# A change to a kernel

A Trainium2 kernel in raw Bass. Each change is traced through the code before it is run; then its result is given, and at the end why.

## The inputs

The reference program's inputs, by name, type and shape:

~~~text
x: float32 [64, 32, 256]
ctx_1024: float32 [64, 257, 256]
mask_Bx1xSxS2_bf0: bool [64, 1, 32, 257]
L0_xattn_q_w: float32 [256, 256]
L0_xattn_q_b: float32 [256]
L0_xattn_k_w: float32 [256, 256]
L0_xattn_k_b: float32 [256]
L0_xattn_v_w: float32 [256, 256]
L0_xattn_v_b: float32 [256]
L0_xattn_o_w: float32 [256, 256]
L0_xattn_o_b: float32 [256]
L0_attn_Wq: float32 [256, 256]
L0_attn_bq: float32 [256]
L0_attn_Wk: float32 [256, 256]
L0_attn_bk: float32 [256]
L0_attn_Wv: float32 [256, 256]
L0_attn_bv: float32 [256]
L0_attn_Wo: float32 [256, 256]
L0_attn_bo: float32 [256]
L0_ffn_weight: float8_e4m3fn [256, 256]
L0_ffn_weight_scale: float32 []
L0_ffn_bias: float32 [256]
L1_xattn_w_q: float32 [256, 256]
L1_xattn_b_q: float32 [256]
L1_xattn_w_k: float32 [256, 256]
L1_xattn_b_k: float32 [256]
L1_xattn_w_v: float32 [256, 256]
L1_xattn_b_v: float32 [256]
L1_xattn_w_o: float32 [256, 256]
L1_xattn_b_o: float32 [256]
L1_attn_gate_w1: float32 [256, 64]
L1_attn_gate_b1: float32 [64]
L1_attn_gate_w2: float32 [64, 32]
L1_attn_gate_b2: float32 [32]
L1_attn_U_w: float32 [256, 32]
L1_attn_V_w: float32 [256, 32]
L1_attn_conv_w: float32 [256, 3]
L1_attn_out_w: float32 [32, 256]
L1_attn_out_b: float32 [256]
L1_ffn_router_w: float32 [256, 8]
L1_ffn_router_b: float32 [8]
L1_ffn_sw1: float32 [256, 512]
L1_ffn_sb1: float32 [512]
L1_ffn_sw2: float32 [512, 256]
L1_ffn_sb2: float32 [256]
L1_ffn_rw1: float32 [8, 256, 512]
L1_ffn_rb1: float32 [8, 512]
L1_ffn_rw2: float32 [8, 512, 256]
L1_ffn_rb2: float32 [8, 256]
~~~

## The kernel

This version passes the check below. Parts that the changes do not touch are left out, as marked.

~~~python
from contextlib import ExitStack
import numpy as np
import concourse.bass as bass
from concourse import mybir
F32 = mybir.dt.float32
F32R = mybir.dt.float32r
BF16 = mybir.dt.bfloat16
I32 = mybir.dt.int32
U8 = mybir.dt.uint8
FP8 = mybir.dt.float8e4
ALU = mybir.AluOpType
ACT = mybir.ActivationFunctionType
AX = mybir.AxisListType
B, S, D = 64, 32, 256
SK = 257
SP = SK + SK % 2
P = 128
NT = B * S // P
BT = P // S
H, DH = 16, 16
G = H // BT
L = BT
LAST = 32 + 2 * G
KC = D // P
U = 4
R, GH = 32, 64
E, HID = 8, 512
HM = HID // P
TG = 4
TOP = 2
SLOTS = (TOP * B * S + E * (P - 1)) // P
SB = 4
EPS = 1e-5
MASKED = -1e30
CAUSAL = -1e9
def build(nc, a):
    with ExitStack() as ctx:
        def sb(name, shape, dt=F32):
            return ctx.enter_context(nc.sbuf_tensor(name, shape, dt))
        def sem(name):
            return ctx.enter_context(nc.semaphore(name))
        x1_weights = ctx.enter_context(ExitStack())
        def x1_sb(name, shape, dt=F32):
            return x1_weights.enter_context(nc.sbuf_tensor(name, shape, dt, side="right"))
        class Scratch(ExitStack):
            def __call__(self, name, shape, dt=F32):
                return self.enter_context(nc.sbuf_tensor(name, shape, dt))
        psum = ctx.enter_context(nc.psum_tensor("psum", [P, 8, 512], F32))
# ... lines 49 to 52 left out
        ident = sb("ident", [P, P])
# ... lines 54 to 70 left out
        def link(dve, ins, n=1):
            ins.then_inc(chain, 1)
            chained[0] += 1
            dve.wait_ge(chain, chained[0])
# ... lines 75 to 89 left out
        def dve_rstd(dve, n):
            dve.wait_ge(sqrt_ready, layers.index(n) + 1)
            r, s = ln_rstd[:, :], ln_tmp[:, 1, :]
            link(dve, nc.vector.reciprocal(r, ln_tmp[:, 0, :]))
            link(dve, nc.vector.scalar_tensor_tensor(out=s, in0=ln_mv[:, :, 1], scalar=eps[:, 0:1], in1=r,
                                                     op0=ALU.add, op1=ALU.mult))
            link(dve, nc.vector.tensor_tensor(s, s, r, ALU.mult))
            link(dve, nc.vector.tensor_scalar(s, s, -0.5, 1.5, ALU.mult, ALU.add))
            ins = nc.vector.tensor_tensor(r, r, s, ALU.mult)
            ins.then_inc(rstd_ready, 1)
            dve.wait_ge(rstd_ready, layers.index(n) + 1)
        def dve_normalise(t, out):
            return nc.vector.tensor_scalar(out, x[:, t, :], ln_mv[:, t, 0:1], ln_rstd[:, bass.ds(t, 1)],
                                           ALU.subtract, ALU.mult)
# ... lines 104 to 112 left out
        sm = {s: sem(f"small_{s}") for s in (
            "norm_ready", "xT_done", "xT_ready", "biased", "qk_done", "v_done", "v_ready", "rope_parts", "rope_ready", "qkT_done",
            "kbd_ready", "qT_ready", "scores_done", "max_ready", "shifted", "exp_ready", "sum_ready", "rinv_ready", "p_scaled",
            "pT_ready", "pv_done", "heads_ready", "oT_done", "oT_ready", "out_done", "x_biased", "x_updated", "stats_ready")}
# ... lines 117 to 126 left out
        def bank(u, k):
            return psum[:, 2 * u + k, :]
# ... lines 129 to 295 left out
                    nc.vector.tensor_tensor(qk, bank(u, 1), c.b_qk[:], ALU.add).then_inc(sm["biased"], 1)
# ... lines 297 to 308 left out
                    nc.vector.tensor_tensor(qk, cs3, sn3, ALU.add).then_inc(sm["rope_ready"], 1)
# ... lines 310 to 327 left out
                    nc.vector.tensor_reduce(top, sc, AX.X, ALU.max).then_inc(sm["max_ready"], 1)
# ... lines 329 to 380 left out
        ROUNDS = NT // U
# ... lines 382 to 503 left out
        J = BT * G
# ... lines 505 to 570 left out
        ORDER = [(0, "k0", 1, 0), (1, "k1", 1, 0), (2, "plT", 1, -1), (3, "v", 1, 0),
# ... lines 572 to 574 left out
        PIECES = len(ORDER)
        LEAD = 13
        HJ = J // 2
        STACK = 2 * 32 + HJ
        def kv_bank(n):
            return psum[:, n % 2, :]
        def place(kind, b=0):
            return next(n for n, (_, k, bb, _) in enumerate(ORDER) if (k, bb) == (kind, b))
        def kv_count(n, t):
            return PIECES // 2 * (t + 1) + n // 2 - (LEAD // 2 - n % 2)
        def kv_free(eng, n, t):
            eng.wait_ge(x1[f"kv{n % 2}_free"], kv_count(n, t))
        def kv_done(eng, n, t):
            eng.wait_ge(x1[f"kv{n % 2}_done"], kv_count(n, t))
        def kv_taken(eng, n, t):
            eng.wait_ge(x1[f"kv{n % 2}_free"], kv_count(n, t) + 1)
# ... lines 591 to 601 left out
        def parts(v, w):
            return ((v[0], w[0]), (v[0], w[1]), (v[1], w[0]))
# ... lines 604 to 737 left out
            def tile(t, par, before, own, after):
                there = {-1: before, 0: own, 1: after}
                for s in range(J):
                    if after:
                        if s in (3, 4):
                            context_high(act, t + 1, 1 - par, s - 3)
                        if s == 7:
                            mask(act, t + 1, 1 - par)
                        if s == 11:
                            hold(act, x1["qbd_ready"], 2 * (t + 1))
                            if not before:
                                act.wait_ge(x1["q_swapped"], NT // U)
                            queries_high(act, t + 1)
                    if own:
                        act.wait_ge(x1["max_ready"], J * t + s + 1)
                        nc.scalar.activation(x1_p[:, s, :], psum[:, 2 + s % 2, 0:SK], ACT.Exp, bias=x1_nmax[:, s:s + 1],
                                             accum_out=x1_sum[:, s:s + 1]).then_inc(x1["exp_ready"], 1)
                    for n, (at, _, _, whose) in enumerate(ORDER):
                        if at == s and there[whose]:
                            take(n, t)
# ... lines 758 to 805 left out
            def tile(t, par, before, own, after):
                there = {-1: before, 0: own, 1: after}
                for s in range(J):
                    if own:
                        dve.wait_ge(x1["scores_done"], J * t + s + 1)
                        nc.vector.tensor_reduce(x1_nmax[:, s:s + 1], psum[:, 2 + s % 2, 0:SK], AX.X, ALU.max,
                                                negate=True).then_inc(x1["max_ready"], 1)
                    if before if s < 2 else own:
                        dve.wait_ge(x1["pT_done"], J * t + s - 1)
                        if s >= 4 or before:
                            dve.wait_ge(x1["pv_done"], J * t + s - 3)
                        nc.vector.tensor_copy(x1_pT[:, s % 2, :, :].rearrange("p c n -> p (c n)"),
                                              psum[:, 4 + s % 2, 0:D]).then_inc(x1["pT_ready"], 1)
                    for n, (at, _, _, whose) in enumerate(ORDER):
                        if at == s - 1 and there[whose]:
                            take(n, t)
                    if s == 0 and own:
                        take(place("vl"), t - 1)
                    if s == 3 and before:
                        dve.wait_ge(x1["exp_ready"], J * t)
                        inverse(1, 2 * t - 1)
                    if s == 4 and before:
                        heads(1, 2 * t - 1)
                    if s == 11 and own:
                        dve.wait_ge(x1["exp_ready"], J * t + HJ)
                        inverse(0, 2 * t)
                    if s == 12 and own:
                        heads(0, 2 * t)
                    if s == 15 and before:
                        n = place("out")
                        hold(dve, x1[f"kv{n % 2}_free"], kv_count(n, t) + 1)
                        nc.vector.bn_stats(bn_out[:, bass.ds(t - 1, 1), :].rearrange("p o c -> p (o c)"),
                                           x[:, bass.ds(t - 1, 1), :].rearrange("p o c -> p (o c)")).then_inc(x1["stats_ready"], 1)
# ... lines 839 to 874 left out
            def tile(t, par, before, own, after):
                if after:
                    if before:
                        pool.wait_ge(x1["scores_done"], J * t)
                    x1_context(pool, t + 1, 1 - par)
                if own:
                    if before:
                        pool.wait_ge(x1["last_done"], 2 * t)
                    kv_taken(pool, place("vl"), t - 1)
                    shape = [STACK, 2, G, 64]
                    for h in range(2):
                        ins = nc.gpsimd.tensor_tensor(
                            x1_vlbd[:, h].rearrange("p (b g) d -> p b g d", b=2),
                            x1_vls[:, h * D:(h + 1) * D].rearrange("p (g d) -> p g d", g=G).unsqueeze(1).broadcast_to(shape),
                            row_pick[:].rearrange("p (b g) -> p b g", b=2).unsqueeze(3).broadcast_to(shape), ALU.mult)
                    ins.then_inc(x1["vlbd_ready"], 1)
                if after:
                    queries(t + 1)
                    for h in range(2):
                        pool.wait_ge(x1["scores_done"], J * t + HJ * (h + 1))
                        spread(t + 1, h)
# ... lines 896 to 908 left out
        def turned(u):
            return psum[:, 5 + 2 * (u // 2), (u % 2) * D:(u % 2 + 1) * D]
# ... lines 911 to 948 left out
            def turn(i):
                for u in range(U):
                    pe.wait_ge(mx["norm_ready"], U * i + u + 1)
                    for k in range(KC):
                        mm = nc.tensor.transpose(turned(u)[:, k * P:(k + 1) * P], sm_xn[:, u, k * P:(k + 1) * P], ident[:])
                    mm.then_inc(mx["xT_done"], 1)
# ... lines 955 to 1002 left out
        me_rb = sb("me_rb", [P, E])
        me_before = sb("me_before", [P, E, E])
        me = {s: sem(f"moe1_{s}") for s in (
            "weights_loaded", "experts_loaded", "lT_done", "lT_ready", "logits_done", "logits_read", "exp_ready", "sel_ready", "counted",
            "slots_ready", "expert_ready", "rows_written", "stored", "mixed")}
        used = {"norm_ready": "norm_ready", "xT_done": "qT_done", "xT_ready": "qT_ready", "up_done": "exponent_ready", "h_ready": "magic_ready", "down_done": "out_done", "acc_ready": "x_updated", "x_biased": "x_biased", "s_biased": "scaled", "s_h_ready": "q_ready", "s_up_done": "amax_ready", "hT_done": "added", "hT_ready": "stats_ready"}
        me.update({s: f8[was] for s, was in used.items()})
        later = {"sT_done": "xT_done", "sT_ready": "xT_ready", "y_done": "out_done", "y_ready": "x_updated"}
        me.update({s: mx[was] for s, was in later.items()})
        def ready(eng, name, n):
            eng.wait_ge(me[name], (NT if name in used or name in later else 0) + n)
        row_loaded = [sem(f"moe1_row_loaded{u}") for u in range(SB)]
        y_stored = [sem(f"moe1_y_stored{u}") for u in range(SB)]
        y_gathered = [sem(f"moe1_y_gathered{gr}") for gr in range(NT // TG)]
        me_rows = nc.dram_tensor("moe1_rows", (SLOTS * P, D), F32).ap()
        me_outs = nc.dram_tensor("moe1_outs", (SLOTS * P, D), F32).ap()
        NG = NT // TG
        PAIRS = U // 2
        def turned_tokens(i, v):
            return psum[:, PAIRS * (i % 2) + v, :]
        def logits():
            return psum[:, 7, 0:NT * E].rearrange("p (t e) -> p t e", t=NT)
        def counts(k):
            return psum[:, 6, k * NT * E:(k + 1) * NT * E]
        def moe_prep_vector(dve):
            dve.wait_ge(me["weights_loaded"], 16 * 11)
            dve_rstd(dve, "moe1")
            for t in range(NT):
                dve_normalise(t, me_xn[:, t, :]).then_inc(me["norm_ready"], 1)
        def moe_prep_tensor(pe):
            pe.wait_ge(me["weights_loaded"], 16 * 11)
            def turn(i):
                for v in range(PAIRS):
                    for n in range(2):
                        t = U * i + 2 * v + n
                        ready(pe, "norm_ready", t + 1)
                        for k in range(KC):
                            mm = nc.tensor.transpose(turned_tokens(i, v)[:, (n * KC + k) * P:(n * KC + k + 1) * P],
                                                     me_xn[:, t, k * P:(k + 1) * P], ident[:])
                    mm.then_inc(me["xT_done"], 1)
            turn(0)
            for i in range(NG):
                if i + 1 < NG:
                    turn(i + 1)
                ready(pe, "xT_ready", PAIRS * (i + 1))
                if i >= 2:
                    pe.wait_ge(me["lT_ready"], i - 1)
                for k in range(KC):
                    mm = nc.tensor.matmul(psum[0:E, 4 + i % 2, :], me_rw[:, k, :], me_xT[:, k, i * U * P:(i + 1) * U * P],
                                          start=(k == 0), stop=(k == KC - 1))
                mm.then_inc(me["lT_done"], 1)
            pe.wait_ge(me["lT_ready"], NG)
            for t in range(NT):
                mm = nc.tensor.transpose(psum[:, 7, t * E:(t + 1) * E], me_lT[:, t * P:(t + 1) * P], ident[0:E, 0:E])
            mm.then_inc(me["logits_done"], 1)
        def moe_prep_scalar(act):
            act_sqrt(act, "moe1")
            def turn(i):
                for v in range(PAIRS):
                    n = PAIRS * i + v
                    ready(act, "xT_done", n + 1)
                    nc.scalar.activation(me_xT[:, :, n * 2 * P:(n + 1) * 2 * P].rearrange("p k (u s) -> p k u s", u=2),
                                         turned_tokens(i, v).rearrange("p (u k s) -> p k u s", u=2, k=KC),
                                         ACT.Copy).then_inc(me["xT_ready"], 1)
            turn(0)
            for i in range(NG):
                if i + 1 < NG:
                    turn(i + 1)
                act.wait_ge(me["lT_done"], i + 1)
                nc.scalar.activation(me_lT[:, i * U * P:(i + 1) * U * P], psum[0:E, 4 + i % 2, :], ACT.Copy).then_inc(me["lT_ready"], 1)
            act.wait_ge(me["logits_read"], 1)
            nc.scalar.activation(me_pr[:], me_pr[:], ACT.Exp).then_inc(me["exp_ready"], 1)
        def moe_gates(dve):
            wide = [P, NT, E]
            dve.wait_ge(me["logits_done"], 1)
            link(dve, nc.vector.tensor_tensor(me_pr[:], logits(), me_rb[:].unsqueeze(1).broadcast_to(wide), ALU.add))
            link(dve, nc.vector.tensor_reduce(me_st[:], me_pr[:], AX.X, ALU.max))
            nc.vector.tensor_tensor(me_pr[:], me_pr[:], me_st[:].unsqueeze(2).broadcast_to(wide), ALU.subtract).then_inc(me["logits_read"], 1)
            dve.wait_ge(me["exp_ready"], 1)
            link(dve, nc.vector.tensor_reduce(me_st[:], me_pr[:], AX.X, ALU.add))
            link(dve, nc.vector.reciprocal(me_st[:], me_st[:]))
            link(dve, nc.vector.tensor_tensor(me_pr[:], me_pr[:], me_st[:].unsqueeze(2).broadcast_to(wide), ALU.mult))
            full = [P, NT, E, E]
            mine, other = me_pr[:].unsqueeze(3).broadcast_to(full), me_pr[:].unsqueeze(2).broadcast_to(full)
            link(dve, nc.vector.tensor_tensor(me_cmp, other, mine, ALU.is_equal))
            link(dve, nc.vector.tensor_tensor(me_cmp, me_cmp, me_before[:].unsqueeze(1).broadcast_to(full), ALU.mult))
            link(dve, nc.vector.tensor_tensor(me_cmp2, other, mine, ALU.is_gt))
            link(dve, nc.vector.tensor_tensor(me_cmp, me_cmp, me_cmp2, ALU.add))
            link(dve, nc.vector.tensor_reduce(me_rank[:], me_cmp, AX.X, ALU.add))
            nc.vector.tensor_scalar(me_sel[:].rearrange("p e t -> p t e"), me_rank[:], 2.0, None, ALU.is_lt).then_inc(me["sel_ready"], 1)
            for c in range(TOP):
                link(dve, nc.vector.tensor_scalar(me_pick[:, c], me_rank[:], float(c), None, ALU.is_equal))
        def moe_slots(dve):
            dve.wait_ge(me["counted"], 1)
            wide = [P, E, NT]
            before, count = (counts(k).rearrange("p (e t) -> p e t", e=E) for k in range(2))
            link(dve, nc.vector.tensor_tensor_scan(me_run[:].rearrange("p e t -> p (e t)"), me_keep[:], counts(1), 0.0, ALU.mult, ALU.add))
            link(dve, nc.vector.tensor_scalar(me_whole[:], me_run[:, :, NT - 1], float(P - 1), None, ALU.add))
            link(dve, nc.vector.tensor_scalar(me_whole[:], me_whole[:], B * S * TOP - P, None, ALU.bitwise_and))
            link(dve, nc.vector.tensor_copy(me_size[:], me_whole[:]))
            link(dve, nc.vector.tensor_tensor_scan(me_end[:], me_one[:], me_size[:], 0.0, ALU.mult, ALU.add))
            link(dve, nc.vector.tensor_tensor(me_size[:], me_end[:], me_size[:], ALU.subtract))
            link(dve, nc.vector.tensor_tensor(me_run[:], me_run[:], me_size[:].unsqueeze(2).broadcast_to(wide), ALU.add))
            link(dve, nc.vector.tensor_tensor(me_run[:], me_run[:], count, ALU.subtract))
            link(dve, nc.vector.tensor_tensor(me_run[:], me_run[:], before, ALU.add))
            both = [P, TOP, NT, E]
            link(dve, nc.vector.tensor_tensor(me_prod[:], me_pick[:],
                                              me_run[:].rearrange("p e t -> p t e").unsqueeze(1).broadcast_to(both), ALU.mult))
            link(dve, nc.vector.tensor_reduce(me_slot_f[:], me_prod[:], AX.X, ALU.add))
            nc.vector.tensor_copy(me_slot[:], me_slot_f[:]).then_inc(me["slots_ready"], 1)
            tiles = [1, SLOTS, E]
            link(dve, nc.vector.tensor_tensor(me_past[:], me_end[0:1].unsqueeze(1).broadcast_to(tiles),
                                              me_first[0:1].unsqueeze(2).broadcast_to(tiles), ALU.is_le))
            link(dve, nc.vector.tensor_reduce(me_owner_f[:], me_past[:], AX.X, ALU.add))
            nc.vector.tensor_scalar(me_owner[:], me_owner_f[:], float(E - 1), None, ALU.min).then_inc(me["expert_ready"], 1)
            link(dve, nc.vector.tensor_tensor(me_prod[:], me_pick[:], me_pr[:].unsqueeze(1).broadcast_to(both), ALU.mult))
            link(dve, nc.vector.tensor_reduce(me_gate[:], me_prod[:], AX.X, ALU.add))
        def shared_psum(gr, tau):
            return psum[:, 4 + tau // 2, (tau % 2) * D:(tau % 2) * D + D]
        def shared_tensor(pe, groups):
            def up(gr):
                for m in range(HM):
                    if gr > 0:
                        ready(pe, "h_ready", HM * (gr - 1) + m + 1)
                    for k in range(KC):
                        mm = nc.tensor.matmul(psum[:, m, :], me_ws[:, 0, k * HID + m * P:k * HID + (m + 1) * P],
                                              me_xT[:, k, gr * TG * P:(gr + 1) * TG * P], start=(k == 0), stop=(k == KC - 1))
                    mm.then_inc(me["up_done"], 1)
            def down(gr):
                if gr > 0:
                    ready(pe, "acc_ready", TG * gr)
                for m in range(HM):
                    ready(pe, "h_ready", HM * gr + m + 1)
                    for tau in range(TG):
                        mm = nc.tensor.matmul(shared_psum(gr, tau), me_h[:, gr % 2, m, tau * P:(tau + 1) * P],
                                              me_ws[:, 1, m * D:(m + 1) * D], start=(m == 0 and tau % 2 == 0),
                                              stop=(m == HM - 1), skip_group_check=True)
                mm.then_inc(me["down_done"], 1)
            if groups[0] > 0:
                ready(pe, "s_biased", SLOTS)
                ready(pe, "y_ready", SLOTS)
            up(groups[0])
            up(groups[1])
            for gr in groups:
                if gr == 0:
                    count_tokens(pe)
                down(gr)
                if gr + 2 in groups:
                    up(gr + 2)
        def count_tokens(pe):
            pe.wait_ge(me["sel_ready"], 1)
            for k in range(2):
                mm = nc.tensor.matmul(psum[:, 6, k * NT * E:(k + 1) * NT * E], me_count[:, k, :],
                                      me_sel[:].rearrange("p e t -> p (e t)"), start=(k == 0), stop=(k == 1), skip_group_check=True)
            mm.then_inc(me["counted"], 1)
        def shared_scalar(act, groups):
            for gr in groups:
                for m in range(HM):
                    if gr > 1:
                        ready(act, "down_done", gr - 1)
                    ready(act, "up_done", HM * gr + m + 1)
                    nc.scalar.activation(me_h[:, gr % 2, m, :], psum[:, m, :], ACT.Gelu, bias=me_b1[:, m:m + 1]).then_inc(me["h_ready"], 1)
        def shared_vector(dve, groups):
            for gr in groups:
                ready(dve, "down_done", gr + 1)
                ready(dve, "x_biased", TG * (gr + 1))
                for tau in range(TG):
                    t = TG * gr + tau
                    nc.vector.tensor_tensor(x[:, t, :], shared_psum(gr, tau), x[:, t, :], ALU.add).then_inc(me["acc_ready"], 1)
        def expert_of(eng, i):
            return eng.value_load(me_owner[0:1, i:i + 1], min_val=0, max_val=E - 1)
        def slot_tensor(pe):
            pe.wait_ge(me["expert_ready"], 1)
            pe.wait_ge(me["experts_loaded"], 16 * (E + 2))
            ready(pe, "h_ready", HM * NG // 2)
            ready(pe, "acc_ready", NT // 2)
            def turn(i):
                pe.wait_ge(row_loaded[i % SB], 16 * (i // SB + 1))
                if i >= 2:
                    ready(pe, "sT_ready", i - 1)
                for k in range(KC):
                    mm = nc.tensor.transpose(psum[:, 4 + i % 2, k * P:(k + 1) * P], me_row[:, i % SB, k * P:(k + 1) * P], ident[:])
                mm.then_inc(me["sT_done"], 1)
            turn(0)
            e = expert_of(pe, 0)
# ... lines 1188 to 1215 left out
        def slot_scalar(act):
            def turn(i):
                ready(act, "sT_done", i + 1)
                if i >= 2:
                    ready(act, "s_up_done", i - 1)
                nc.scalar.activation(me_sT[:, i % 2].rearrange("p k s -> p (k s)"), psum[:, 4 + i % 2, 0:D], ACT.Copy).then_inc(me["sT_ready"], 1)
            turn(0)
            for i in range(SLOTS):
                if i + 1 < SLOTS:
                    turn(i + 1)
                ready(act, "s_biased", i + 1)
                if i >= 2:
                    ready(act, "hT_done", i - 1)
                nc.scalar.activation(me_sh[:, i % 2, :], me_sb[:, i % 2, :], ACT.Gelu).then_inc(me["s_h_ready"], 1)
        def slot_vector(dve):
            dve.wait_ge(me["expert_ready"], 1)
            dve.wait_ge(me["experts_loaded"], 16 * (E + 2))
            e = expert_of(dve, 0)
            for i in range(SLOTS + 1):
                if i < SLOTS:
                    ready(dve, "s_up_done", i + 1)
                    if i >= 2:
                        ready(dve, "s_h_ready", i - 1)
                    b = me_eb1[:, bass.ds(e, 1), :].rearrange("p e c -> p (e c)")
                    nc.vector.tensor_tensor(me_sb[:, i % 2, :], psum[:, i % 2, :], b, ALU.add).then_inc(me["s_biased"], 1)
                if i > 0:
                    ready(dve, "y_done", i)
                    if i > SB:
                        dve.wait_ge(y_stored[(i - 1) % SB], 16 * ((i - 1) // SB))
                    b = me_eb2[:, bass.ds(own, 1), :].rearrange("p e c -> p (e c)")
                    nc.vector.tensor_tensor(me_y[:, (i - 1) % SB, :], psum[:, 6 + (i - 1) % 2, 0:D], b, ALU.add).then_inc(me["y_ready"], 1)
                own = e
                if i + 1 < SLOTS:
                    e = expert_of(dve, i + 1)
                if i < SLOTS:
                    ready(dve, "hT_done", i + 1)
                    if i >= 2:
                        ready(dve, "y_done", i - 1)
                    nc.vector.tensor_copy(me_hT[:, i % 2].rearrange("p m s -> p (m s)"), psum[:, 2 + i % 2, :]).then_inc(me["hT_ready"], 1)
        def mix_experts(dve, tokens):
            for t in tokens:
                dve.wait_ge(y_gathered[t // TG], 16 * TOP * TG)
                ready(dve, "acc_ready", t + 1)
                link(dve, nc.vector.scalar_tensor_tensor(out=x[:, t, :], in0=me_got[:, 0, t, :], scalar=me_gate[:, 0, t:t + 1], in1=x[:, t, :],
                                               op0=ALU.mult, op1=ALU.add))
                nc.vector.scalar_tensor_tensor(out=x[:, t, :], in0=me_got[:, 1, t, :], scalar=me_gate[:, 1, t:t + 1], in1=x[:, t, :],
                                               op0=ALU.mult, op1=ALU.add).then_inc(me["mixed"], 1)
        def moe_pool(pool):
            pool.wait_ge(me["weights_loaded"], 16 * 11)
            for t in range(NT):
                ready(pool, "norm_ready", t + 1)
                nc.gpsimd.tensor_tensor(x[:, t, :], x[:, t, :], me_b2[:], ALU.add).then_inc(me["x_biased"], 1)
            pool.wait_ge(me["slots_ready"], 1)
            for t in range(NT):
                for c in range(TOP):
                    nc.gpsimd.indirect_dma_start(me_rows, bass.IndirectOffsetOnAxis(me_slot[:, c, t:t + 1], 0), me_xn[:, t, :],
                                                 None).then_inc(me["rows_written"], 16)
            for u in range(SB):
                pool.wait_ge(y_stored[u], 16 * len(range(u, SLOTS, SB)))
            for t in range(NT):
                for c in range(TOP):
                    nc.gpsimd.indirect_dma_start(me_got[:, c, t, :], None, me_outs,
                                                 bass.IndirectOffsetOnAxis(me_slot[:, c, t:t + 1], 0)).then_inc(y_gathered[t // TG], 16)
        def moe_sync(sp):
            sp.wait_ge(mx["norm_ready"], 1)
            sp.wait_ge(mx["xT_done"], 1)
            sp.wait_ge(mx["xT_ready"], 1)
            sp.wait_ge(mx["x_biased"], 1)
            for dst, src in ((me_keep, "keep"), (me_one, "one"), (me_first, "first"), (me_count, "count")):
                sp.dma_start(dst[:], a[f"moe1_{src}"]).then_inc(me["weights_loaded"], 16)
            for e in range(E):
                sp.dma_start(me_w[:, e], a["moe1_w"][e]).then_inc(me["experts_loaded"], 16)
            for dst, src in ((me_eb1, "eb1"), (me_eb2, "eb2")):
                sp.dma_start(dst[:], a[f"moe1_{src}"]).then_inc(me["experts_loaded"], 16)
            sp.wait_ge(me["rows_written"], 16 * TOP * NT)
            def load(i):
                if i >= SB:
                    ready(sp, "sT_done", i - SB + 1)
                sp.dma_start(me_row[:, i % SB, :], me_rows[i * P:(i + 1) * P, :]).then_inc(row_loaded[i % SB], 16)
            for i in range(SB):
                load(i)
            for i in range(SLOTS):
                if i + SB < SLOTS:
                    load(i + SB)
                ready(sp, "y_ready", i + 1)
                sp.dma_start(me_outs[i * P:(i + 1) * P, :], me_y[:, i % SB, :]).then_inc(y_stored[i % SB], 16)
            for gr in range(NG):
                sp.wait_ge(me["mixed"], TG * (gr + 1))
                sp.dma_start(out_tiles[:, TG * gr:TG * (gr + 1), :], x[:, TG * gr:TG * (gr + 1), :]).then_inc(me["stored"], 16)
            sp.wait_ge(me["stored"], 16 * NG)
        with Scratch() as scratch:
            for c in smalls:
# ... lines 1308 to 1373 left out
        with Scratch() as scratch:
# ... lines 1375 to 1392 left out
            me_size = scratch("me_size", [P, E])
            me_end = scratch("me_end", [P, E])
            me_slot_f = scratch("me_slot_f", [P, TOP, NT])
            me_slot = scratch("me_slot", [P, TOP, NT], mybir.dt.uint32)
            me_gate = scratch("me_gate", [P, TOP, NT])
            me_past = scratch("me_past", [1, SLOTS, E])
            me_owner_f = scratch("me_owner_f", [1, SLOTS])
            me_owner = scratch("me_owner", [1, SLOTS], I32)
            me_row = scratch("me_row", [P, SB, D])
            me_sT = scratch("me_sT", [P, 2, KC, P])
            me_sb = scratch("me_sb", [P, 2, HID])
            me_sh = scratch("me_sh", [P, 2, HID])
            me_hT = scratch("me_hT", [P, 2, HM, P])
            me_y = scratch("me_y", [P, SB, D])
            me_lT = me_h[0:E, 0].rearrange("e m s -> e (m s)")
            me_cmp, me_cmp2 = (v[:].rearrange("p a (t e f) -> p (a t) e f", e=E, f=E) for v in (me_sb, me_sh))
        with Scratch() as scratch:
# ... lines 1410 to 1413 left out
        def _(sp):
# ... lines 1415 to 1433 left out
            for dst, src in ((x1_wq, "wq"), (x1_wk, "wk"), (x1_wv, "wv"), (x1_wo, "wo"), (x1_bq, "bq"), (x1_bk, "bk"),
                             (x1_bv, "bv"), (x1_bo, "bo")):
                sp.dma_start(dst[:], a[f"xattn1_{src}"]).then_inc(x1["weights_loaded"], 16)
            for dst, src in ((mx_w[:], "w"), (mx_b1[:], "b1"), (mx_w2[:], "w2"), (mx_b2[on_u, :], "b2"), (mx_conv[:], "conv"),
                             (mx_wo[on_u, :], "wo"), (mx_bo[:], "bo"), (mx_keep[on_v, :], "keep")):
                sp.dma_start(dst, a[f"mix1_{src}"]).then_inc(mx["weights_loaded"], 16)
            for dst, src in ((me_ws, "ws"), (me_b1, "b1"), (me_b2, "b2"), (me_rw, "rw"), (me_rb, "rb"), (me_before, "before")):
                sp.dma_start(dst[:], a[f"moe1_{src}"]).then_inc(me["weights_loaded"], 16)
            sp.dma_start(me_rows.rearrange("(p n) (k c) -> p (n k) c", p=P, c=P),
                         ident[:].unsqueeze(1).broadcast_to([P, SLOTS * KC, P])).then_inc(me["weights_loaded"], 16)
            sp.dma_start(x1_ctx[:], a["ctx"][0]).then_inc(x1["ctx_loaded"], 16)
            sp.dma_start(x1_mask8[:], a["mask"][0]).then_inc(x1["mask_loaded"], 16)
            with sp.Fori(1, NT) as t:
# ... lines 1447 to 1468 left out
        def _(act):
# ... lines 1470 to 1475 left out
            mix_scalar(act)
            moe_prep_scalar(act)
            nc.scalar.preload_act_table(ACT.Gelu)
            shared_scalar(act, range(NG // 2))
            slot_scalar(act)
            shared_scalar(act, range(NG // 2, NG))
        @block.vector
        def _(dve):
# ... lines 1484 to 1504 left out
            moe_prep_vector(dve)
            moe_gates(dve)
            moe_slots(dve)
            shared_vector(dve, range(NG // 2))
            slot_vector(dve)
            mix_experts(dve, range(0, NT // 2))
            for gr in range(NG // 2, NG):
# ... lines 1512 to 1514 left out
        def _(pool):
            pool.sem_inc(x1["mask_ready"], 1)
            nc.gpsimd.memset(sm_vbd[:], 0.0).then_inc(sm_zeroed, 1)
            pool.wait_ge(consts_loaded, 16 * 8)
            nc.gpsimd.tensor_copy(ident_b[:], ident[:]).then_inc(consts_cast, 1)
# ... lines 1520 to 1530 left out
def layout(inputs):
    f = {k: np.asarray(v) for k, v in inputs.items()}
    out = {}
    rows = lambda w: np.ascontiguousarray(w.reshape(KC, P, -1).transpose(1, 0, 2))
    wide = lambda v: np.ascontiguousarray(np.broadcast_to(v.reshape(1, -1), (P, v.size)))
# ... lines 1536 to 1589 left out
    out["moe1_keep"] = wide(np.tile((np.arange(NT) != 0).astype(np.float32), E))
    out["moe1_one"] = np.ones((P, E), np.float32)
    out["moe1_first"] = wide(P * np.arange(SLOTS, dtype=np.float32))
    out["moe1_count"] = np.stack([np.triu(np.ones((P, P), np.float32), 1), np.ones((P, P), np.float32)], axis=1)
    p = np.arange(P)
    out["ident"] = np.eye(P, dtype=np.float32)
    out["eps"] = np.full((P, 1), EPS, np.float32)
# ... lines 1597 to 1605 left out
    for row in range(3):
# ... lines 1607 to 1611 left out
def kernel(**inputs):
# ... lines 1613 to 1617 left out
    for name, v in arrays.items():
        args[name] = nc.dram_tensor(f"in_{name}", v.shape, mybir.dt.from_np(v.dtype), kind="ExternalInput").ap()
    args["out"] = nc.dram_tensor("out_x", (B * S, D), F32, kind="ExternalOutput").ap()
# ... lines 1621 to 1624 left out
~~~

## The check

Each version is built for the chip and then run in the instruction-level simulator with its race detector on. The run must end, and the outputs must be finite and agree with the reference within bounds. A version can fail by a data race, a semaphore race, a deadlock, NaN or inf, wrong values, a read of memory that it has not written, or a refusal by the build. The simulator fills memory that was never written with NaN and refuses most reads of bytes that still belong to an earlier tile.

## Change 1, to the kernel above

~~~diff
--- before.py
+++ after.py
@@ -1003,19 +1003,20 @@
         me_rb = sb("me_rb", [P, E])
         me_before = sb("me_before", [P, E, E])
         me = {s: sem(f"moe1_{s}") for s in (
-            "weights_loaded", "experts_loaded", "lT_done", "lT_ready", "logits_done", "logits_read", "exp_ready", "sel_ready", "counted",
-            "slots_ready", "expert_ready", "rows_written", "stored", "mixed")}
+            "weights_loaded", "experts_loaded", "lT_done", "lT_ready", "logits_read", "exp_ready", "slots_ready", "rows_written", "stored", "mixed")}
         used = {"norm_ready": "norm_ready", "xT_done": "qT_done", "xT_ready": "qT_ready", "up_done": "exponent_ready", "h_ready": "magic_ready", "down_done": "out_done", "acc_ready": "x_updated", "x_biased": "x_biased", "s_biased": "scaled", "s_h_ready": "q_ready", "s_up_done": "amax_ready", "hT_done": "added", "hT_ready": "stats_ready"}
         me.update({s: f8[was] for s, was in used.items()})
         later = {"sT_done": "xT_done", "sT_ready": "xT_ready", "y_done": "out_done", "y_ready": "x_updated"}
         me.update({s: mx[was] for s, was in later.items()})
+        early = {"low_ready": "xT_done", "high_ready": "xT_ready", "here_ready": "biased", "place_ready": "qk_done", "listed": "v_done", "list_ready": "v_ready", "counted": "rope_ready", "sel_ready": "max_ready", "expert_ready": "exp_ready", "logits_done": "scores_done"}
+        me.update({s: sm[was] for s, was in early.items()})
         def ready(eng, name, n):
-            eng.wait_ge(me[name], (NT if name in used or name in later else 0) + n)
+            eng.wait_ge(me[name], (NT if name in used or name in later else 2 * NT if name in early else 0) + n)
         row_loaded = [sem(f"moe1_row_loaded{u}") for u in range(SB)]
         y_stored = [sem(f"moe1_y_stored{u}") for u in range(SB)]
-        y_gathered = [sem(f"moe1_y_gathered{gr}") for gr in range(NT // TG)]
-        me_rows = nc.dram_tensor("moe1_rows", (SLOTS * P, D), F32).ap()
-        me_outs = nc.dram_tensor("moe1_outs", (SLOTS * P, D), F32).ap()
+        y_loaded = [sem(f"moe1_y_loaded{gr}") for gr in range(NT // TG)]
+        me_rows = nc.dram_tensor("moe1_rows", (NT * P, D), F32).ap()
+        me_outs = nc.dram_tensor("moe1_outs", ((TOP * NT + SLOTS) * P, D), F32).ap()
         NG = NT // TG
         PAIRS = U // 2
         def turned_tokens(i, v):
@@ -1025,12 +1026,12 @@
         def counts(k):
             return psum[:, 6, k * NT * E:(k + 1) * NT * E]
         def moe_prep_vector(dve):
-            dve.wait_ge(me["weights_loaded"], 16 * 11)
+            dve.wait_ge(me["weights_loaded"], 16 * 14)
             dve_rstd(dve, "moe1")
             for t in range(NT):
                 dve_normalise(t, me_xn[:, t, :]).then_inc(me["norm_ready"], 1)
         def moe_prep_tensor(pe):
-            pe.wait_ge(me["weights_loaded"], 16 * 11)
+            pe.wait_ge(me["weights_loaded"], 16 * 14)
             def turn(i):
                 for v in range(PAIRS):
                     for n in range(2):
@@ -1074,7 +1075,7 @@
             nc.scalar.activation(me_pr[:], me_pr[:], ACT.Exp).then_inc(me["exp_ready"], 1)
         def moe_gates(dve):
             wide = [P, NT, E]
-            dve.wait_ge(me["logits_done"], 1)
+            ready(dve, "logits_done", 1)
             link(dve, nc.vector.tensor_tensor(me_pr[:], logits(), me_rb[:].unsqueeze(1).broadcast_to(wide), ALU.add))
             link(dve, nc.vector.tensor_reduce(me_st[:], me_pr[:], AX.X, ALU.max))
             nc.vector.tensor_tensor(me_pr[:], me_pr[:], me_st[:].unsqueeze(2).broadcast_to(wide), ALU.subtract).then_inc(me["logits_read"], 1)
@@ -1093,7 +1094,7 @@
             for c in range(TOP):
                 link(dve, nc.vector.tensor_scalar(me_pick[:, c], me_rank[:], float(c), None, ALU.is_equal))
         def moe_slots(dve):
-            dve.wait_ge(me["counted"], 1)
+            ready(dve, "counted", 1)
             wide = [P, E, NT]
             before, count = (counts(k).rearrange("p (e t) -> p e t", e=E) for k in range(2))
             link(dve, nc.vector.tensor_tensor_scan(me_run[:].rearrange("p e t -> p (e t)"), me_keep[:], counts(1), 0.0, ALU.mult, ALU.add))
@@ -1109,7 +1110,19 @@
             link(dve, nc.vector.tensor_tensor(me_prod[:], me_pick[:],
                                               me_run[:].rearrange("p e t -> p t e").unsqueeze(1).broadcast_to(both), ALU.mult))
             link(dve, nc.vector.tensor_reduce(me_slot_f[:], me_prod[:], AX.X, ALU.add))
-            nc.vector.tensor_copy(me_slot[:], me_slot_f[:]).then_inc(me["slots_ready"], 1)
+            link(dve, nc.vector.tensor_copy(me_slot[:], me_slot_f[:].rearrange("p c t -> p (c t)")))
+            link(dve, nc.vector.tensor_scalar(me_part[:], me_slot[:], P - 1, None, ALU.bitwise_and))
+            nc.vector.tensor_copy(me_low[:], me_part[:]).then_inc(me["low_ready"], 1)
+            ready(dve, "low_ready", 1)
+            link(dve, nc.vector.tensor_tensor(me_high[:], me_slot_f[:].rearrange("p c t -> p (c t)"), me_low[:], ALU.subtract))
+            place = [P, TOP * NT, SLOTS]
+            nc.vector.tensor_tensor(me_at, me_high[:].unsqueeze(2).broadcast_to(place),
+                                    me_first[:].unsqueeze(1).broadcast_to(place), ALU.is_equal).then_inc(me["high_ready"], 1)
+            ready(dve, "high_ready", 1)
+            nc.vector.tensor_tensor(me_place[:, :, 1], me_at, me_tile[:].unsqueeze(2).broadcast_to(place),
+                                    ALU.mult).then_inc(me["place_ready"], 1)
+            for c in range(TOP):
+                tokens_here(c)
             tiles = [1, SLOTS, E]
             link(dve, nc.vector.tensor_tensor(me_past[:], me_end[0:1].unsqueeze(1).broadcast_to(tiles),
                                               me_first[0:1].unsqueeze(2).broadcast_to(tiles), ALU.is_le))
@@ -1117,6 +1130,21 @@
             nc.vector.tensor_scalar(me_owner[:], me_owner_f[:], float(E - 1), None, ALU.min).then_inc(me["expert_ready"], 1)
             link(dve, nc.vector.tensor_tensor(me_prod[:], me_pick[:], me_pr[:].unsqueeze(1).broadcast_to(both), ALU.mult))
             link(dve, nc.vector.tensor_reduce(me_gate[:], me_prod[:], AX.X, ALU.add))
+        def tokens_here(c):
+            here = [P, NT, P]
+            n = slice(c * NT, (c + 1) * NT)
+            nc.vector.tensor_tensor(me_here[:, n, :], me_low[:, n].unsqueeze(2).broadcast_to(here),
+                              me_lane[:].unsqueeze(1).broadcast_to(here), ALU.is_equal).then_inc(me["here_ready"], 1)
+        def moe_list(dve):
+            ready(dve, "listed", 1)
+            row, tile = (psum[:, 7, v * SLOTS:(v + 1) * SLOTS] for v in range(2))
+            link(dve, nc.vector.tensor_scalar(me_full[:], row, 0.0, None, ALU.is_gt))
+            link(dve, nc.vector.tensor_tensor(me_goal_f[:], me_full[:], me_spare[:], ALU.mult))
+            link(dve, nc.vector.tensor_tensor(me_goal_f[:], me_spare[:], me_goal_f[:], ALU.subtract))
+            link(dve, nc.vector.tensor_tensor(me_goal_f[:], me_goal_f[:], me_full[:], ALU.subtract))
+            link(dve, nc.vector.tensor_tensor(me_goal_f[:], me_goal_f[:], row, ALU.add))
+            link(dve, nc.vector.tensor_tensor(me_goal[:], me_goal_f[:], tile, ALU.add))
+            nc.vector.tensor_scalar(me_token[:], me_goal[:], B * S - 1, None, ALU.bitwise_and).then_inc(me["list_ready"], 1)
         def shared_psum(gr, tau):
             return psum[:, 4 + tau // 2, (tau % 2) * D:(tau % 2) * D + D]
         def shared_tensor(pe, groups):
@@ -1142,19 +1170,33 @@
                 ready(pe, "s_biased", SLOTS)
                 ready(pe, "y_ready", SLOTS)
             up(groups[0])
+            if groups[0] == 0:
+                count_tokens(pe)
             up(groups[1])
             for gr in groups:
-                if gr == 0:
-                    count_tokens(pe)
                 down(gr)
                 if gr + 2 in groups:
                     up(gr + 2)
+                elif gr == 0:
+                    list_tokens(pe)
         def count_tokens(pe):
-            pe.wait_ge(me["sel_ready"], 1)
+            ready(pe, "sel_ready", 1)
             for k in range(2):
                 mm = nc.tensor.matmul(psum[:, 6, k * NT * E:(k + 1) * NT * E], me_count[:, k, :],
                                       me_sel[:].rearrange("p e t -> p (e t)"), start=(k == 0), stop=(k == 1), skip_group_check=True)
             mm.then_inc(me["counted"], 1)
+        def list_tokens(pe):
+            ready(pe, "place_ready", 2)
+            for c in range(TOP):
+                ready(pe, "here_ready", c + 1)
+                for t in range(NT):
+                    n = c * NT + t
+                    mm = nc.tensor.matmul(psum[:, 7, 0:2 * SLOTS], me_here[:, n, :], me_place[:, n].rearrange("p v h -> p (v h)"),
+                                          start=(n == 0), stop=(n == TOP * NT - 1))
+            mm.then_inc(me["listed"], 1)
+        def tokens_place(act):
+            ready(act, "high_ready", 1)
+            nc.scalar.activation(me_place[:, :, 0], me_at, ACT.Copy, scale=me_row1[:, 0:1]).then_inc(me["place_ready"], 1)
         def shared_scalar(act, groups):
             for gr in groups:
                 for m in range(HM):
@@ -1172,7 +1214,7 @@
         def expert_of(eng, i):
             return eng.value_load(me_owner[0:1, i:i + 1], min_val=0, max_val=E - 1)
         def slot_tensor(pe):
-            pe.wait_ge(me["expert_ready"], 1)
+            ready(pe, "expert_ready", 1)
             pe.wait_ge(me["experts_loaded"], 16 * (E + 2))
             ready(pe, "h_ready", HM * NG // 2)
             ready(pe, "acc_ready", NT // 2)
@@ -1221,14 +1263,14 @@
                 nc.scalar.activation(me_sT[:, i % 2].rearrange("p k s -> p (k s)"), psum[:, 4 + i % 2, 0:D], ACT.Copy).then_inc(me["sT_ready"], 1)
             turn(0)
             for i in range(SLOTS):
-                if i + 1 < SLOTS:
-                    turn(i + 1)
                 ready(act, "s_biased", i + 1)
                 if i >= 2:
                     ready(act, "hT_done", i - 1)
                 nc.scalar.activation(me_sh[:, i % 2, :], me_sb[:, i % 2, :], ACT.Gelu).then_inc(me["s_h_ready"], 1)
+                if i + 1 < SLOTS:
+                    turn(i + 1)
         def slot_vector(dve):
-            dve.wait_ge(me["expert_ready"], 1)
+            ready(dve, "expert_ready", 1)
             dve.wait_ge(me["experts_loaded"], 16 * (E + 2))
             e = expert_of(dve, 0)
             for i in range(SLOTS + 1):
@@ -1254,51 +1296,55 @@
                     nc.vector.tensor_copy(me_hT[:, i % 2].rearrange("p m s -> p (m s)"), psum[:, 2 + i % 2, :]).then_inc(me["hT_ready"], 1)
         def mix_experts(dve, tokens):
             for t in tokens:
-                dve.wait_ge(y_gathered[t // TG], 16 * TOP * TG)
+                dve.wait_ge(y_loaded[t // TG], 16 * TOP)
                 ready(dve, "acc_ready", t + 1)
                 link(dve, nc.vector.scalar_tensor_tensor(out=x[:, t, :], in0=me_got[:, 0, t, :], scalar=me_gate[:, 0, t:t + 1], in1=x[:, t, :],
                                                op0=ALU.mult, op1=ALU.add))
                 nc.vector.scalar_tensor_tensor(out=x[:, t, :], in0=me_got[:, 1, t, :], scalar=me_gate[:, 1, t:t + 1], in1=x[:, t, :],
                                                op0=ALU.mult, op1=ALU.add).then_inc(me["mixed"], 1)
         def moe_pool(pool):
-            pool.wait_ge(me["weights_loaded"], 16 * 11)
+            pool.wait_ge(me["weights_loaded"], 16 * 14)
             for t in range(NT):
                 ready(pool, "norm_ready", t + 1)
                 nc.gpsimd.tensor_tensor(x[:, t, :], x[:, t, :], me_b2[:], ALU.add).then_inc(me["x_biased"], 1)
-            pool.wait_ge(me["slots_ready"], 1)
-            for t in range(NT):
-                for c in range(TOP):
-                    nc.gpsimd.indirect_dma_start(me_rows, bass.IndirectOffsetOnAxis(me_slot[:, c, t:t + 1], 0), me_xn[:, t, :],
-                                                 None).then_inc(me["rows_written"], 16)
-            for u in range(SB):
-                pool.wait_ge(y_stored[u], 16 * len(range(u, SLOTS, SB)))
-            for t in range(NT):
-                for c in range(TOP):
-                    nc.gpsimd.indirect_dma_start(me_got[:, c, t, :], None, me_outs,
-                                                 bass.IndirectOffsetOnAxis(me_slot[:, c, t:t + 1], 0)).then_inc(y_gathered[t // TG], 16)
+            ready(pool, "list_ready", 1)
+            pool.wait_ge(me["rows_written"], 16 * NG)
+            def gather(i):
+                if i >= SB:
+                    ready(pool, "sT_done", i - SB + 1)
+                nc.gpsimd.indirect_dma_start(me_row[:, i % SB, :], None, me_rows,
+                                             bass.IndirectOffsetOnAxis(me_token[:, i:i + 1], 0)).then_inc(row_loaded[i % SB], 16)
+            for i in range(SB):
+                gather(i)
+            for i in range(SLOTS):
+                if i + SB < SLOTS:
+                    gather(i + SB)
+                ready(pool, "y_ready", i + 1)
+                nc.gpsimd.indirect_dma_start(me_outs, bass.IndirectOffsetOnAxis(me_goal[:, i:i + 1], 0), me_y[:, i % SB, :],
+                                             None).then_inc(y_stored[i % SB], 16)
         def moe_sync(sp):
             sp.wait_ge(mx["norm_ready"], 1)
             sp.wait_ge(mx["xT_done"], 1)
             sp.wait_ge(mx["xT_ready"], 1)
             sp.wait_ge(mx["x_biased"], 1)
-            for dst, src in ((me_keep, "keep"), (me_one, "one"), (me_first, "first"), (me_count, "count")):
+            for dst, src in ((me_keep, "keep"), (me_one, "one"), (me_first, "first"), (me_count, "count"), (me_lane, "lane"),
+                             (me_tile, "tile"), (me_spare, "spare"), (me_row1, "row1")):
                 sp.dma_start(dst[:], a[f"moe1_{src}"]).then_inc(me["weights_loaded"], 16)
             for e in range(E):
                 sp.dma_start(me_w[:, e], a["moe1_w"][e]).then_inc(me["experts_loaded"], 16)
             for dst, src in ((me_eb1, "eb1"), (me_eb2, "eb2")):
                 sp.dma_start(dst[:], a[f"moe1_{src}"]).then_inc(me["experts_loaded"], 16)
-            sp.wait_ge(me["rows_written"], 16 * TOP * NT)
-            def load(i):
-                if i >= SB:
-                    ready(sp, "sT_done", i - SB + 1)
-                sp.dma_start(me_row[:, i % SB, :], me_rows[i * P:(i + 1) * P, :]).then_inc(row_loaded[i % SB], 16)
-            for i in range(SB):
-                load(i)
-            for i in range(SLOTS):
-                if i + SB < SLOTS:
-                    load(i + SB)
-                ready(sp, "y_ready", i + 1)
-                sp.dma_start(me_outs[i * P:(i + 1) * P, :], me_y[:, i % SB, :]).then_inc(y_stored[i % SB], 16)
+            rows = me_rows.rearrange("(t p) c -> p t c", p=P)
+            for gr in range(NG):
+                ready(sp, "norm_ready", TG * (gr + 1))
+                sp.dma_start(rows[:, TG * gr:TG * (gr + 1), :], me_xn[:, TG * gr:TG * (gr + 1), :]).then_inc(me["rows_written"], 16)
+            for u in range(SB):
+                sp.wait_ge(y_stored[u], 16 * len(range(u, SLOTS, SB)))
+            outs = me_outs[0:TOP * NT * P, :].rearrange("(n p) c -> p n c", p=P)
+            for gr in range(NG):
+                for c in range(TOP):
+                    n = c * NT + TG * gr
+                    sp.dma_start(me_got[:, c, TG * gr:TG * (gr + 1), :], outs[:, n:n + TG, :]).then_inc(y_loaded[gr], 16)
             for gr in range(NG):
                 sp.wait_ge(me["mixed"], TG * (gr + 1))
                 sp.dma_start(out_tiles[:, TG * gr:TG * (gr + 1), :], x[:, TG * gr:TG * (gr + 1), :]).then_inc(me["stored"], 16)
@@ -1393,17 +1439,33 @@
             me_size = scratch("me_size", [P, E])
             me_end = scratch("me_end", [P, E])
             me_slot_f = scratch("me_slot_f", [P, TOP, NT])
-            me_slot = scratch("me_slot", [P, TOP, NT], mybir.dt.uint32)
+            me_slot = scratch("me_slot", [P, TOP * NT], I32)
+            me_part = scratch("me_part", [P, TOP * NT], I32)
+            me_low = scratch("me_low", [P, TOP * NT])
+            me_high = scratch("me_high", [P, TOP * NT])
+            me_lane = scratch("me_lane", [P, P])
+            me_tile = scratch("me_tile", [P, TOP * NT])
+            me_spare = scratch("me_spare", [P, SLOTS])
+            me_row1 = scratch("me_row1", [P, 1])
+            me_full = scratch("me_full", [P, SLOTS])
+            me_goal_f = scratch("me_goal_f", [P, SLOTS])
+            me_goal = scratch("me_goal", [P, SLOTS], mybir.dt.uint32)
+            me_token = scratch("me_token", [P, SLOTS], mybir.dt.uint32)
             me_gate = scratch("me_gate", [P, TOP, NT])
             me_past = scratch("me_past", [1, SLOTS, E])
             me_owner_f = scratch("me_owner_f", [1, SLOTS])
             me_owner = scratch("me_owner", [1, SLOTS], I32)
-            me_row = scratch("me_row", [P, SB, D])
-            me_sT = scratch("me_sT", [P, 2, KC, P])
+            me_in = scratch("me_in", [P, SB * D + 2 * KC * P])
+            me_row = me_in[:, 0:SB * D].rearrange("p (u c) -> p u c", u=SB)
+            me_sT = me_in[:, SB * D:].rearrange("p (i k s) -> p i k s", i=2, k=KC)
+            me_place = me_in[:].bitcast(BF16)[:, 0:TOP * NT * 2 * SLOTS].rearrange("p (n v h) -> p n v h", v=2, h=SLOTS)
             me_sb = scratch("me_sb", [P, 2, HID])
             me_sh = scratch("me_sh", [P, 2, HID])
-            me_hT = scratch("me_hT", [P, 2, HM, P])
-            me_y = scratch("me_y", [P, SB, D])
+            me_at = me_sh[:].rearrange("p i c -> p (i c)").bitcast(BF16)[:, 0:TOP * NT * SLOTS].rearrange("p (n h) -> p n h", h=SLOTS)
+            me_out = scratch("me_out", [P, 2 * HM * P + SB * D])
+            me_hT = me_out[:, 0:2 * HM * P].rearrange("p (i m s) -> p i m s", i=2, m=HM)
+            me_y = me_out[:, 2 * HM * P:].rearrange("p (u c) -> p u c", u=SB)
+            me_here = me_out[:].bitcast(BF16).rearrange("p (n q) -> p n q", q=P)
             me_lT = me_h[0:E, 0].rearrange("e m s -> e (m s)")
             me_cmp, me_cmp2 = (v[:].rearrange("p a (t e f) -> p (a t) e f", e=E, f=E) for v in (me_sb, me_sh))
         with Scratch() as scratch:
@@ -1439,8 +1501,6 @@
                 sp.dma_start(dst, a[f"mix1_{src}"]).then_inc(mx["weights_loaded"], 16)
             for dst, src in ((me_ws, "ws"), (me_b1, "b1"), (me_b2, "b2"), (me_rw, "rw"), (me_rb, "rb"), (me_before, "before")):
                 sp.dma_start(dst[:], a[f"moe1_{src}"]).then_inc(me["weights_loaded"], 16)
-            sp.dma_start(me_rows.rearrange("(p n) (k c) -> p (n k) c", p=P, c=P),
-                         ident[:].unsqueeze(1).broadcast_to([P, SLOTS * KC, P])).then_inc(me["weights_loaded"], 16)
             sp.dma_start(x1_ctx[:], a["ctx"][0]).then_inc(x1["ctx_loaded"], 16)
             sp.dma_start(x1_mask8[:], a["mask"][0]).then_inc(x1["mask_loaded"], 16)
             with sp.Fori(1, NT) as t:
@@ -1505,6 +1565,7 @@
             moe_prep_vector(dve)
             moe_gates(dve)
             moe_slots(dve)
+            moe_list(dve)
             shared_vector(dve, range(NG // 2))
             slot_vector(dve)
             mix_experts(dve, range(0, NT // 2))
@@ -1590,6 +1651,10 @@
     out["moe1_keep"] = wide(np.tile((np.arange(NT) != 0).astype(np.float32), E))
     out["moe1_one"] = np.ones((P, E), np.float32)
     out["moe1_first"] = wide(P * np.arange(SLOTS, dtype=np.float32))
+    out["moe1_lane"] = wide(np.arange(P, dtype=np.float32))
+    out["moe1_tile"] = wide(P * np.arange(TOP * NT, dtype=np.float32))
+    out["moe1_spare"] = (P * (TOP * NT + np.arange(SLOTS))[None] + np.arange(P)[:, None]).astype(np.float32)
+    out["moe1_row1"] = (1 + np.arange(P, dtype=np.float32)).reshape(P, 1)
     out["moe1_count"] = np.stack([np.triu(np.ones((P, P), np.float32), 1), np.ones((P, P), np.float32)], axis=1)
     p = np.arange(P)
     out["ident"] = np.eye(P, dtype=np.float32)
~~~

### Trace

1. The diff, hunk by hunk.
   - Semaphores: `logits_done`, `sel_ready`, `counted`, `expert_ready` move onto `sm` names. New `low_ready`, `high_ready`, `here_ready`, `place_ready`, `listed`, `list_ready` also sit on `sm`. `ready` gains offset `2 * NT` for them. `y_gathered` becomes `y_loaded`; both DRAM tensors are resized.
   - Prep waits: `weights_loaded` 16*11 becomes 16*14.
   - `moe_gates` and `moe_slots`: offset waits; new `me_part`, `me_low`, `me_high`, `me_at`, `me_place[:, :, 1]`, `tokens_here`.
   - New `moe_list` reads PSUM bank 7.
   - `shared_tensor`: `count_tokens` moves up; `list_tokens` comes after `down(0)`.
   - New functions `list_tokens` (PE) and `tokens_place(act)`.
   - `slot_tensor`, `slot_vector`: offset wait. `slot_scalar`: `turn(i + 1)` moves behind the Gelu.
   - `mix_experts`, `moe_pool`, `moe_sync`: gather of rows and scatter of results on Pool, plain loads on SP.
   - Scratch: `me_in`, `me_out` and their views, and small new tensors.
   - SP block: the fill of `me_rows` goes. Vector block: `moe_list(dve)` is added. `layout`: four new inputs.

2. Constants. NT = 64*32/128 = 16, KC = 2, HM = 4, NG = 4. SLOTS = (4096 + 1016)//128 = 39. The offset for `early` is 32.

3. Is 16*14 the right load count? Early SP loads for moe1: `ws, b1, b2, rw, rb, before`, which is 6. `moe_sync` loads keep, one, first, count, lane, tile, spare, row1, which is 8. 6 + 8 = 14. The old 11 was 6 + 1 fill + 4. The counts agree.

4. Do the views fit?
   - `me_in`: 4*256 + 2*2*128 = 1536 fp32 = 3072 bf16; `me_place` takes 32*2*39 = 2496.
   - `me_sh`: 1024 fp32 = 2048 bf16; `me_at` takes 32*39 = 1248.
   - `me_out`: 1024 + 1024 = 2048 fp32 = 4096 bf16, equal to `me_here` at 32*128.
   All fit. The added small tensors come to under 2 KiB per partition, and the total cannot be formed from the printed lines.

5. Are the values exact? `me_place[:, :, 1]` holds 0 or 128*n up to 3968 = 31*128, which needs five significant bits. Row values 1 to 128 need at most seven. bf16 holds them. Sums form in fp32 PSUM with one nonzero term per slot. `goal = row - 1 + 128*n`, and `& 2047` strips the choice c. For an empty slot the goal is spare, 128*(32+h)+p, at most 128*71 - 1, inside (32+39)*128 rows. The indices are in bounds.

6. DVE chain in `moe_slots`. `me_slot` is linked, `me_part` is linked, and `me_low` increments `low_ready`, followed by `ready(dve, "low_ready", 1)`. `me_high` is linked; `me_at` increments `high_ready`, followed by a wait on it. Then `me_place[:, :, 1]` increments `place_ready` by 1. `me_at` overwrites `me_sh`, which `me_cmp2` used; every `me_cmp2` access was linked. The same-engine reads have their waits.

7. `tokens_here(0)` and `tokens_here(1)` write disjoint halves of `me_here`, each with one `here_ready` increment. The PE waits for 32+1 and 32+2. That pair is met if the left-out small attention leaves the reused semaphore at 32, as the offset states.

8. PE order in `shared_tensor(pe, range(2))`: `up(0)`, `count_tokens`, `up(1)`, `down(0)`. For gr = 0, `gr + 2 in groups` tests 2 in range(0, 2), which is false, so `list_tokens(pe)` runs, then `down(1)`. `up(1)` needs `h_ready` 1 to 4 from the Gelus of group 0, which ACT issues after `up_done`. `count_tokens` needs `sel_ready`, from `moe_gates`, which depends on earlier PE transposes and one ACT Exp. No cycle there. Bank 7 is free of `up` (banks 0 to 3) and `down(0)` (banks 4 and 5), and counts use bank 6.

9. `list_tokens` begins with `ready(pe, "place_ready", 2)`, that is `qk_done` at 32 + 2 = 34. Who raises it twice? One increment is the DVE multiply of step 6. The other is in `tokens_place(act)`: `nc.scalar.activation(me_place[:, :, 0], me_at, ACT.Copy, ...).then_inc(me["place_ready"], 1)`.

10. Where is `tokens_place` called? The added lines contain only its `def`. The ACT block, as printed, reads `mix_scalar(act)`, `moe_prep_scalar(act)`, `preload_act_table(ACT.Gelu)`, `shared_scalar(act, range(NG // 2))`, `slot_scalar(act)`, `shared_scalar(act, range(NG // 2, NG))`, and no hunk touches it. `moe_prep_scalar` ends with the Exp and is printed whole; `shared_scalar` holds only waits and Gelus; `slot_scalar` changes only in the order of `turn`. Left-out lines are identical before and after, and the name did not exist before, so they cannot call it either. The only consumer of `high_ready` is DVE itself. Hence `place_ready` receives one increment.

11. Could `qk_done` stand above 32 already? The left-out small attention sets that. The offset `2 * NT` is used uniformly for eleven names, in line with one count per tile over two layers. Its increments are not printed, but a surplus would also release the wait without `me_place[:, :, 0]` being written. Either way the version does not deliver the list; at 32, the value stops at 33 against 34.

12. What happens to the others? PE stops after `down(0)`. DVE passes `moe_slots` and waits in `moe_list` on `listed` 33, whose increment follows `list_tokens`. Pool finishes `x_biased`, then waits on `list_ready`. SP writes the four row groups and then waits on `y_stored`, which only Pool raises. ACT finishes group 0; group 1 Gelus need only `up_done`, already issued. Then `slot_scalar` waits on `sT_done`, raised by the stuck PE. All five engines are blocked.

13. Remaining places. `slot_scalar` with `turn` after the Gelu: PE needs `sT_ready` i+1 and `s_h_ready`; the PE lines are left out in `slot_tensor`, and execution does not get there. In `moe_sync`, rows are written after `norm_ready` 4, 8, 12, 16, and Pool waits for `rows_written` 64 = 16*NG before gathering. Pool scatters wait for `y_ready` i+1, and SP loads outputs only after `y_stored` reaches 16*10, 16*10, 16*10, 16*9, full counts, which the Trainium skill's page "DMA: Bandwidth & Descriptors" names as the sign that the data has landed.

14. Does anything fail before the stall? The new DVE operands are SBUF tensors on all 128 partitions from partition 0, with fp32, bf16 and integer dtypes. Reuse of `me_in` and `me_out` bytes from an earlier scratch rests on left-out lines, though DVE reaches them only after all of `moe_gates`. No printed line shows a race there.

15. Weighing: the missing call is certain on every schedule and stops PE before any list exists. Wrong values or an unwritten read would need a surplus count on a reused semaphore. The forecast is a deadlock, with PE waiting for the second `place_ready`.

Verdict before the run: it deadlocks (chance of passing: 3 in 100).

### Result

The version deadlocked.

~~~text
DeadlockException: Deadlock detected!
simulate(): machine quiescent with 16 timeline(s) still parked — deadlock:
  core 0 I-11176: parked on SemWait { wait: SyncWait { sync_type: semaphore, id: 117, ant_name: Some("small_v_ready"), wait_mode: sem_ge_imm, wait_value: Some(33), wait_reg: None }, receive_overhead_ns: 8 }
  core 0 I-213: parked on SemWait { wait: SyncWait { sync_type: semaphore, id: 238, ant_name: Some("moe1_y_stored0"), wait_mode: sem_ge_imm, wait_value: Some(160), wait_reg: None }, receive_overhead_ns: 0 }
  core 0 I-3074: parked on SemWait { wait: SyncWait { sync_type: semaphore, id: 115, ant_name: Some("small_qk_done"), wait_mode: sem_ge_imm, wait_value: Some(34), wait_reg: None }, receive_overhead_ns: 12 }
  core 0 I-6926: parked on SemWait { wait: SyncWait { sync_type: semaphore, id: 211, ant_name: Some("mix1_xT_done"), wait_mode: sem_ge_imm, wait_value: Some(17), wait_reg: None }, receive_overhead_ns: 8 }
  core 0 I-9456: parked on SemWait { wait: SyncWait { sync_type: semaphore, id: 116, ant_name: Some("small_v_done"), wait_mode: sem_ge_imm, wait_value: Some(33), wait_reg: None }, receive_overhead_ns: 7 }
[cut]
~~~

## Trying a fix

Steps 9 and 10 found it: `tokens_place` is defined but never called, so I-3074 waits on `small_qk_done` for 34 with one of two `place_ready` increments made. `small_v_done`, `small_v_ready` and `moe1_y_stored0` are stuck behind it. ACT must make the call before `slot_scalar`.

~~~diff
--- before.py
+++ after.py
@@ -1538,4 +1538,5 @@
             nc.scalar.preload_act_table(ACT.Gelu)
             shared_scalar(act, range(NG // 2))
+            tokens_place(act)
             slot_scalar(act)
             shared_scalar(act, range(NG // 2, NG))
~~~

The call supplies the missing plane of `me_place` and the second increment. Groups 0 and 1 of the Gelus need only `up`, which PE issues before `list_tokens`, so no cycle arises. `high_ready` orders the read of `me_at`; the later writes to `me_in` and `me_sh` follow `listed`. The Copy with a per-partition scale was never built, and the slot loop, gathers and scatters have not run; left-out lines of `slot_tensor` are the main risk. Chance of passing: 88 in 100.

The patched version passed the check.

The run confirms that the one added call cures the deadlock: it supplies the increment and writes `me_place[:, :, 0]`. The patched version was not run on a chip. The call stands behind group 1's Gelus, so `list_tokens` cannot begin until ACT has issued them. Directly before `shared_scalar` (not run) would also close no cycle, as in `shared_tensor` only `up(0)` and `count_tokens` have to come before `high_ready`. The left-out `slot_tensor` lines, named as a risk, raised no fault.

## Why change 1 failed

The rule comes from the code: a wait for at least a count needs instructions that are really issued and whose increments bring the semaphore to that count. Before the change there was no list to wait for: Pool scattered the rows by `me_slot` after `slots_ready`, which one issued Vector instruction raised. A chip would hang too (not run); the Trainium skill's "Debugging Trainium Hangs" lists unsatisfiable semaphore waits as a usual cause.

The trace in hindsight. The forecast was right: step 10 decided it, and step 12's chain holds. Step 11 is false in "used uniformly for eleven names": `early` has ten. Step 14 is false in "The new DVE operands are SBUF tensors": `row` and `tile` in `moe_list` are slices of `psum[:, 7, ...]`, one PSUM input per instruction. Neither touches the cause. Steps 7 and 11 rested on left-out small attention for the base of 32; the wait for 34 was still parked, so no surplus released it. Step 8 and the try also rested on the left-out PE block for the call of `shared_tensor`; the parked wait for 34 is the one in `list_tokens`, so PE did reach it. The reuse of earlier scratch bytes in step 14 also rested on left-out lines; the patched version has the same layout and passed.

To carry over. When a change adds a helper whose instruction supplies an increment that a wait counts, check that some engine's block calls it, directly or through another function, and count the increments from call sites, not from definitions.
